# A change to a kernel

A Trainium2 kernel in raw Bass for eight cores. Each change is traced through the code before it is run; then its result is given, and at the end why.

## The inputs

From the reference program:

~~~python
kernel_name = 'mk_dlrm_tower_d1_rec_r8_9563c3'
~~~

The reference program's inputs, by name, type and shape, before any split over the cores:

~~~text
dense_ctx: float32 [2048, 16]
ids: int32 [2048, 39]
tbl_0: float32 [125000, 16]
tbl_1: float32 [125000, 16]
tbl_2: float32 [1250, 16]
tbl_3: float32 [12500, 16]
tbl_4: float32 [12500, 16]
tbl_5: float32 [12500, 16]
tbl_6: float32 [1000, 16]
tbl_7: float32 [125000, 16]
tbl_8: float32 [12500, 16]
tbl_9: float32 [125000, 16]
tbl_10: float32 [1250, 16]
tbl_11: float32 [1250, 16]
tbl_12: float32 [125000, 16]
tbl_13: float32 [1250, 16]
tbl_14: float32 [12500, 16]
tbl_15: float32 [125000, 16]
tbl_16: float32 [1000, 16]
tbl_17: float32 [125000, 16]
tbl_18: float32 [1250, 16]
tbl_19: float32 [125000, 16]
tbl_20: float32 [125000, 16]
tbl_21: float32 [1000, 16]
tbl_22: float32 [1250, 16]
tbl_23: float32 [12500, 16]
tbl_24: float32 [12500, 16]
tbl_25: float32 [1250, 16]
tbl_26: float32 [12500, 16]
tbl_27: float32 [1250, 16]
tbl_28: float32 [1250, 16]
tbl_29: float32 [1000, 16]
tbl_30: float32 [1250, 16]
tbl_31: float32 [125000, 16]
tbl_32: float32 [1250, 16]
tbl_33: float32 [12500, 16]
tbl_34: float32 [1250, 16]
tbl_35: float32 [1000, 16]
tbl_36: float32 [1250, 16]
tbl_37: float32 [1250, 16]
tbl_38: float32 [125000, 16]
W_top1: float32 [272, 512]
b_top1: float32 [512]
W_top2: float32 [512, 256]
b_top2: float32 [256]
W_top3: float32 [256, 1]
L0_rec_w0: float32 [39, 39, 128]
L0_rec_w1: float32 [39, 64, 128]
L0_rec_w2: float32 [39, 64, 128]
L0_rec_b0: float32 [128]
L0_rec_b1: float32 [128]
L0_rec_b2: float32 [128]
~~~

## The kernel

This version passes the check below.

~~~python
from collections import namedtuple
from contextlib import ExitStack
import concourse.bass as bass
from concourse import mybir
F32 = mybir.dt.float32
F32R = mybir.dt.float32r
I32 = mybir.dt.int32
ALU = mybir.AluOpType
ACT = mybir.ActivationFunctionType
AX_X = mybir.AxisListType.X
CORES = 8
P = 128
FIELDS = 39
D = 16
S = 128
HALF = S // 2
ROWS = 256
CHUNKS = 16
CHUNK_ROWS = [ROWS // CHUNKS] * CHUNKS
ROW0 = [sum(CHUNK_ROWS[:c]) for c in range(CHUNKS)]
RW = CHUNK_ROWS[0]
W = RW * D
JT = 3
T0 = 7
ROWS0 = JT * FIELDS
LAST0 = (JT - 1) * FIELDS
PARTS0 = [range(0, 4), range(4, T0)]
XROWS = 64
TK = 20
GT = 5
PARTS = TK // GT
SPLIT = [3, 2, 3, 2]
MAX_SPLIT = max(SPLIT)
SPLITS = sum(SPLIT)
WHOLES = TK - SPLITS
SPLIT_TILES = [(layer, part * GT + at) for layer in (1, 2) for part in range(PARTS) for at in range(SPLIT[part])]
WHOLE_TILES = [(layer, part * GT + at) for layer in (1, 2) for part in range(PARTS) for at in range(SPLIT[part], GT)]
PRODS = 5
HIGHS = 5
LOWS = 5
AHEAD = 3
FILLS = PARTS * GT // 2
SLOTS = AHEAD * PARTS
LAG = 2
STEP = P // RW
LOOKUPS = -(-FIELDS // STEP)
N_LOOKUPS = CHUNKS * LOOKUPS
LOOKUP0 = [c * LOOKUPS for c in range(CHUNKS)]
AGAIN = -(-(JT * T0 - 1) // STEP)
GATHER_FIRST = 3
GATHER_EACH = 16
WARM = 10
TOP_AT = 9
Group = namedtuple("Group", "layer chunk part")
def lookups(c):
    return [(f0, min(STEP, FIELDS - f0)) for f0 in range(0, FIELDS, STEP)]
SEL0 = STEP * LOOKUPS
SEL_W = HALF + FIELDS + SEL0
PICK_W = FIELDS + (JT - 1) * T0 + T0 - 1
PAIRED = HALF + FIELDS
SEL_PARTS = 7
def sequence():
    order = [Group(0, 0, part) for part in range(len(PARTS0))]
    for c in range(CHUNKS):
        order += [Group(1, c, part) for part in range(PARTS)]
        if c + 1 < CHUNKS:
            order += [Group(0, c + 1, part) for part in range(len(PARTS0))]
        if c:
            order += [Group(2, c - 1, part) for part in range(PARTS)]
    return order + [Group(2, CHUNKS - 1, part) for part in range(PARTS)]
GROUPS = sequence()
INDEX = {g: n for n, g in enumerate(GROUPS)}
def first_of(layer, c):
    return INDEX[Group(layer, c, 0)]
def last_of(layer, c):
    return INDEX[Group(layer, c, (len(PARTS0) if layer == 0 else PARTS) - 1)]
SUBS = [n for n, g in enumerate(GROUPS) if g.layer]
SUB_OF = {n: s for s, n in enumerate(SUBS)}
def subs_until(n):
    return sum(m <= n for m in SUBS)
def tiles_in(g):
    return len(PARTS0[g.part]) if g.layer == 0 else GT
def split_at(layer, part):
    return (layer - 1) * SPLITS + sum(SPLIT[:part])
def whole_at(layer, part):
    return (layer - 1) * WHOLES + sum(GT - many for many in SPLIT[:part])
def build(nc, dense_t_in, ids, table, w0_fwd, w0_swp, w12, small, wt1, wt2, out):
    H1 = wt1.shape[1]
    H2 = wt2.shape[1]
    M1, M2 = H1 // P, H2 // P
    ctx = ExitStack()
    with ctx:
        def sb(name, shape, dt=F32):
            return ctx.enter_context(nc.sbuf_tensor(name, shape, dt))
        def bank(name):
            return ctx.enter_context(nc.psum_tensor(name, [P, 512], F32))
        def sem(name):
            return ctx.enter_context(nc.semaphore(name))
        x0_rows = nc.dram_tensor("x0_rows", (CHUNKS * XROWS * W,), F32, kind="Internal")
        w0_sb = sb("w0_sb", [P, T0, S])
        w_whole = sb("w_whole", [P, 2 * WHOLES, S])
        w_high = sb("w_high", [P, 2 * SPLITS, S], F32R)
        w_low = sb("w_low", [P, 2 * SPLITS, S], F32R)
        ids_sb = sb("ids_sb", [P, 2, N_LOOKUPS], I32)
        rows_sb = sb("rows_sb", [P, N_LOOKUPS], I32)
        emb = sb("emb", [P, N_LOOKUPS, D])
        pair0 = sb("pair0", [P, 2, T0, W])
        x0_three = sb("x0_three", [P, 2, W])
        xh = sb("xh", [P, SLOTS, GT, W])
        prod = sb("prod", [P, PRODS, GT, W])
        high = sb("high", [P, HIGHS, MAX_SPLIT, W], F32R)
        low = sb("low", [P, LOWS, MAX_SPLIT, W], F32R)
        direct01 = sb("direct01", [P, 2, W])
        direct2 = sb("direct2", [P, 2, W])
        sum01 = sb("sum01", [P, ROWS])
        sum2 = sb("sum2", [P, ROWS])
        small_sb = sb("small_sb", [P, small.shape[1]])
        dense_t = sb("dense_t", [D, ROWS])
        wt1_sb = sb("wt1_sb", [P, 2, H1])
        wt1d_sb = sb("wt1d_sb", [D, H1])
        wt2_sb = sb("wt2_sb", [P, M1, H2])
        ident = sb("ident", [P, P])
        sel_sb = sb("sel_sb", [P, SEL_W + PICK_W + RW])
        x0_two = sb("x0_two", [PAIRED, W], F32R)
        h1 = pair0[:, 0, 0:M1, :]
        h2 = pair0[:, 0, M1:M1 + M2, :]
        y_sb = pair0[0:1, 1, 0, :]
        own_row = sel_sb[:, SEL_W + PICK_W:]
        bias_sb = small_sb[:, 0:3]
        bt1_sb = small_sb[:, 3:3 + M1]
        bt2_sb = small_sb[:, 3 + M1:3 + M1 + M2]
        wt3_sb = small_sb[:, 3 + M1 + M2:3 + M1 + 2 * M2].unsqueeze(2)
        PIECES = 2
        stage = [xh[:, 2 * PARTS + i].rearrange("p t w -> p (t w)")[:, 0:SPLITS * S]
                 .rearrange("p (t s) -> p t s", s=S) for i in range(PIECES)]
        placed = xh[:, PARTS]
        picks = low[0:PAIRED].rearrange("p s t w -> p (s t w)")
        pick_xh, pick_pair = picks[:, 0:TK * P], picks[:, TK * P:TK * P + (T0 + 1) * ROWS0]
        w0_swapped = prod[:, PRODS - 1].rearrange("p t w -> p (t w)")[:, 0:T0 * S].rearrange("p (t s) -> p t s", s=S)
        z0, z1, x0_ps, xk1 = bank("z0"), bank("z1"), bank("x0_ps"), bank("xk1")
        late = ctx.enter_context(nc.psum_tensor("z2_xk2", [P, 4 * 512], F32))
        z2 = [late[:, i * 512:(i + 1) * 512] for i in range(2)]
        xk2 = [late[:, i * 512:(i + 1) * 512] for i in range(2, 4)]
        fill_ps = [b[:, 0:2 * W] for b in (x0_ps, z1, xk1, z2[0], z2[1], xk2[0], xk2[1])]
        FILL_BANK = [0, 1, 2, 3, 4, 5, 6, 0, 3, 4]
        FIRST_FILLS = 3
        first_pairs = late[0:ROWS0, 0:T0 * W].rearrange("p (t w) -> p t w", w=W)
        h1_ps = [b[:, 0:ROWS] for b in (z0, z1, xk1, x0_ps)]
        h2_ps = [b[:, 0:ROWS] for b in xk2]
        y_ps = z0[0:1, ROWS:2 * ROWS]
        s_ids = [sem(f"ids_loaded{i}") for i in range(2)]
        s_rows = sem("table_rows_ready")
        s_w0 = sem("w0_loaded")
        s_stage = [sem(f"w_stage_loaded{i}") for i in range(PIECES)]
        s_whole = [sem(f"w_whole_loaded{layer}") for layer in (1, 2)]
        s_ident = sem("identity_made")
        s_selzero = sem("sel_zeroed")
        s_sel = sem("sel_made")
        s_pick = sem("pair_picks_ready")
        s_pickxh = sem("xh_picks_ready")
        s_gather0 = [sem(f"looked_up0_{n}") for n in range(LOOKUPS)]
        s_placed = sem("lookups_placed")
        s_x0col = sem("x0_columns")
        s_x0high = sem("x0_high_ready")
        s_x0low = sem("x0_low_ready")
        s_spread = sem("first_pairs_spread")
        s_three0 = sem("first_x0_three_ready")
        s_fillps = sem("xh_spread")
        s_fill = sem("xh_filled")
        s_small = sem("small_loaded")
        s_w0zero = sem("w0_zeroed")
        s_w0sum = sem("w0_summed")
        s_whigh = sem("w_high_ready")
        s_wlow = sem("w_low_ready")
        s_wzero = sem("w_whole_zeroed")
        s_gather = [sem(f"looked_up{c}") for c in range(CHUNKS)]
        s_x0 = [sem(f"x0_stored{i}") for i in range(2)]
        s_three = [sem(f"x0_three_loaded{i}") for i in range(2)]
        s_pair0 = [sem(f"pair0_loaded{i}") for i in range(2)]
        s_xh = [sem(f"xh_loaded{slot}") for slot in range(SLOTS)]
        s_x0ps = sem("x0_ps_ready")
        s_xk1 = sem("xk1_ready")
        s_xk2 = sem("xk2_ready")
        s_prod = sem("products_made")
        s_high = sem("highs_made")
        s_low = sem("lows_made")
        s_main = sem("groups_summed")
        s_lowsum = sem("lows_summed")
        s_z = [sem(f"z{layer}_read") for layer in range(3)]
        s_red01 = sem("direct01_reduced")
        s_red2 = sem("direct2_reduced")
        s_top = sem("top_weights_loaded")
        s_h1 = sem("h1_products")
        s_h1a = sem("h1_ready")
        s_h2 = sem("h2_products")
        s_h2a = sem("h2_ready")
        s_y = sem("y_products")
        s_ya = sem("y_ready")
        s_out = sem("out_stored")
        block = ctx.enter_context(nc.Block())
        def x0_at(c, field):
            return (c * XROWS + field) * W
        def xh_slot(c, part):
            return (c * PARTS + part) % SLOTS
        def xh_loads(c):
            return 2 * 16 * (c // AHEAD + (c % AHEAD > 0))
        def loads_of(c):
            return (c + 1) // 2
        def z_of(layer, c):
            return (z0, z1, z2[c % 2])[layer][:, 0:W]
        def prod_tiles(n):
            g = GROUPS[n]
            return prod[0:ROWS0 if g.layer == 0 else P, n % PRODS, 0:tiles_in(g), :]
        def prod_sub(s):
            many = SPLIT[GROUPS[SUBS[s]].part]
            return prod[:, SUBS[s] % PRODS, 0:many, :]
        def high_sub(s):
            return high[:, s % HIGHS, 0:SPLIT[GROUPS[SUBS[s]].part], :]
        def low_sub(s):
            return low[:, s % LOWS, 0:SPLIT[GROUPS[SUBS[s]].part], :]
        def piece(i):
            return slice(i * SPLITS, (i + 1) * SPLITS)
        @block.sync
        def _(sp):
            for i, some in enumerate((slice(0, LOOKUPS), slice(LOOKUPS, N_LOOKUPS))):
                sp.dma_start(ids_sb[:, :, some], ids[:, :, some]).then_inc(s_ids[i], 16)
            sp.dma_start(w0_sb[0:ROWS0], w0_fwd).then_inc(s_w0, 16)
            sp.dma_start(w0_swapped[0:ROWS0], w0_swp).then_inc(s_w0, 16)
            for n in range(LOOKUPS):
                sp.wait_ge(s_gather0[n], 16)
            def load_weights(i):
                sp.dma_start(stage[i], w12[:, piece(i), :]).then_inc(s_stage[i], 16)
                sp.dma_start(w_whole[:, i * WHOLES:(i + 1) * WHOLES, :],
                             w12[:, 2 * SPLITS + i * WHOLES:2 * SPLITS + (i + 1) * WHOLES, :]
                             ).then_inc(s_whole[i], 16)
            load_weights(0)
            def store_x0(c):
                sp.wait_ge(s_gather[c], 16 * LOOKUPS)
                full, used = LOOKUPS - 1, RW * lookups(c)[-1][1]
                for field, n0, n1, rows in ((0, 0, full, P), (0, full, LOOKUPS, used), (FIELDS, 0, AGAIN, P)):
                    sp.dma_start(bass.AP(x0_rows, x0_at(c, field) + n0 * P * D, [[D, rows], [P * D, n1 - n0], [1, D]]),
                                 emb[0:rows, LOOKUP0[c] + n0:LOOKUP0[c] + n1, :]).then_inc(s_x0[c % 2], 16)
            def wait_stored(c):
                sp.wait_ge(s_x0[c % 2], 16 * 3 * loads_of(c))
            def load_pair0(c):
                wait_stored(c)
                if c >= 2:
                    sp.wait_ge(s_prod, last_of(0, c - 2) + 1)
                    if c > 2:
                        sp.wait_ge(s_x0ps, c - 2)
                for j in range(JT):
                    sp.dma_start(x0_three[j * FIELDS:(j + 1) * FIELDS, c % 2, :],
                                 bass.AP(x0_rows, x0_at(c, 0), [[W, FIELDS], [1, W]])).then_inc(s_three[c % 2], 16)
                for j in range(JT):
                    sp.dma_start(pair0[j * FIELDS:(j + 1) * FIELDS, c % 2],
                                 bass.AP(x0_rows, x0_at(c, j * T0), [[W, FIELDS], [1, T0 * W]])
                                 ).then_inc(s_pair0[c % 2], 16)
            def load_xh(c, part):
                slot = xh_slot(c, part)
                for lo, field in ((0, 2 * part), (HALF, 2 * part + 1)):
                    sp.dma_start(xh[lo:lo + HALF, slot],
                                 bass.AP(x0_rows, x0_at(c, field * GT), [[0, HALF], [1, GT * W]])
                                 ).then_inc(s_xh[slot], 16)
            store_x0(1)
            load_weights(1)
            for c in range(1, AHEAD):
                load_pair0(c)
                store_x0(c + 1)
                sp.wait_ge(s_x0col, 1)
                if c == AHEAD - 1:
                    sp.wait_ge(s_wlow, PIECES)
                for part in range(PARTS):
                    load_xh(c, part)
            for c in range(3, CHUNKS):
                load_pair0(c)
                if c + 1 < CHUNKS:
                    store_x0(c + 1)
                for part in range(PARTS):
                    sp.wait_ge(s_prod, INDEX[Group(2, c - AHEAD, part)] + 1)
                    load_xh(c, part)
                if c == TOP_AT:
                    sp.dma_start(wt1_sb[:], wt1[0:2 * P, :].rearrange("(k p) m -> p k m", p=P)).then_inc(s_top, 16)
                    sp.dma_start(wt1d_sb[:], wt1[2 * P:2 * P + D, :]).then_inc(s_top, 16)
                    sp.dma_start(wt2_sb[:], wt2.rearrange("(k p) m -> p k m", p=P)).then_inc(s_top, 16)
            sp.wait_ge(s_ya, 1)
            sp.dma_start(out.rearrange("b o -> o b"), y_sb).then_inc(s_out, 16)
            sp.wait_ge(s_out, 16)
        @block.gpsimd
        def _(pool):
            def look_up(at):
                pool.indirect_dma_start(emb[:, at, :], None, table,
                                        bass.IndirectOffsetOnAxis(ap=rows_sb[:, at:at + 1], axis=0)
                                        ).then_inc(s_gather[at // LOOKUPS] if at >= LOOKUPS else s_gather0[at], 16)
            pool.memset(ident[:], 0.0).then_inc(s_ident, 1)
            pool.wait_ge(s_ident, 1)
            pool.affine_select(ident[:], ident[:], [[-1, P]], ALU.not_equal, 1.0, base=0, channel_multiplier=1
                               ).then_inc(s_ident, 1)
            for i, some in enumerate((slice(0, LOOKUPS), slice(LOOKUPS, N_LOOKUPS))):
                pool.wait_ge(s_ids[i], 16)
                pool.tensor_tensor(rows_sb[:, some], ids_sb[:, 0, some], ids_sb[:, 1, some], ALU.add).then_inc(s_rows, 1)
                pool.wait_ge(s_rows, i + 1)
                for n in range(some.start, min(some.stop, GATHER_FIRST * LOOKUPS)):
                    look_up(n)
            at = GATHER_FIRST * LOOKUPS
            for s in range(len(SUBS)):
                pool.wait_ge(s_high, s + 1)
                if s == 0:
                    pool.wait_ge(s_fillps, FILLS)
                if s >= LOWS:
                    pool.wait_ge(s_lowsum, s - LOWS + 1)
                pool.tensor_tensor(low_sub(s), prod_sub(s), high_sub(s).bitcast(F32), ALU.subtract).then_inc(s_low, 1)
                if at < N_LOOKUPS and (s < GATHER_EACH or s % (2 * PARTS) < LOOKUPS):
                    look_up(at)
                    at += 1
        @block.scalar
        def _(act):
            act.wait_ge(s_ids[0], 16)
            act.dma_start(small_sb[:], small).then_inc(s_small, 16)
            act.dma_start(dense_t[:], dense_t_in).then_inc(s_small, 16)
            act.wait_ge(s_sel, SEL_PARTS)
            def pick_from(first, pattern):
                return bass.AP(sel_sb, SEL_W + first, [[SEL_W + PICK_W + RW, PAIRED]] + pattern)
            act.activation(pick_pair[:, 0:ROWS0].rearrange("p (j f) -> p j f", f=FIELDS),
                           pick_from(0, [[0, JT], [1, FIELDS]]), ACT.Copy).then_inc(s_pick, 1)
            act.activation(pick_pair[:, ROWS0:].rearrange("p (t j f) -> p t j f", j=JT, f=FIELDS),
                           pick_from(0, [[1, T0], [T0, JT], [1, FIELDS]]), ACT.Copy).then_inc(s_pick, 1)
            for part in range(PARTS):
                act.activation(pick_xh[:, part * GT * P:(part + 1) * GT * P]
                               .rearrange("p (t h k) -> p t h k", h=2, k=HALF),
                               pick_from(2 * part * GT, [[1, GT], [GT, 2], [0, HALF]]), ACT.Copy).then_inc(s_pickxh, 1)
            def fill(i):
                act.wait_ge(s_fillps, i + 1)
                act.activation(xh[:, 0:PARTS].rearrange("p s t w -> p (s t w)")[:, 2 * i * W:2 * (i + 1) * W],
                               fill_ps[FILL_BANK[i]], ACT.Copy).then_inc(s_fill, 1)
            def split_weights(i):
                act.wait_ge(s_stage[i], 16)
                act.activation(w_high[:, piece(i), :], stage[i], ACT.Copy).then_inc(s_whigh, 1)
            act.wait_ge(s_x0col, 1)
            act.activation(x0_two[:], z1[0:PAIRED, 0:W], ACT.Copy).then_inc(s_x0high, 1)
            act.wait_ge(s_spread, 1)
            act.activation(x0_three[0:ROWS0, 0, :], x0_ps[0:ROWS0, 0:W], ACT.Copy).then_inc(s_three0, 1)
            for i in range(FIRST_FILLS):
                fill(i)
            split_weights(0)
            act.wait_ge(s_small, 2 * 16)
            def relu(dst, layer, c, lo, hi):
                return act.activation(dst, z_of(layer, c)[lo:hi], ACT.Relu, bias=bias_sb[lo:hi, layer:layer + 1])
            def copy_x0(c):
                act.wait_ge(s_three[c % 2], 16 * JT * loads_of(c))
                act.wait_ge(s_prod, last_of(0, c - 1) + 1)
                if c == 1:
                    act.wait_ge(s_fill, FILLS)
                act.activation(x0_ps[0:ROWS0, 0:W], x0_three[0:ROWS0, c % 2, :], ACT.Copy).then_inc(s_x0ps, 1)
            def activate0(c):
                act.wait_ge(s_main, last_of(0, c) + 1)
                if c == 0:
                    act.wait_ge(s_fill, FIRST_FILLS)
                else:
                    act.wait_ge(s_prod, last_of(1, c - 1) + 1)
                relu(xk1[0:HALF, 0:W], 0, c, 0, HALF)
                relu(xk1[HALF:S, 0:W], 0, c, 0, HALF).then_inc(s_xk1, 1)
                if c >= 2:
                    act.wait_ge(s_red01, c - 1)
                relu(direct01[0:HALF, c % 2, :], 0, c, HALF, S).then_inc(s_z[0], 1)
            def activate1(c):
                act.wait_ge(s_lowsum, subs_until(last_of(1, c)))
                if c >= 2:
                    act.wait_ge(s_prod, last_of(2, c - 2) + 1)
                relu(xk2[c % 2][0:HALF, 0:W], 1, c, 0, HALF)
                relu(xk2[c % 2][HALF:S, 0:W], 1, c, 0, HALF).then_inc(s_xk2, 1)
                relu(direct01[HALF:S, c % 2, :], 1, c, HALF, S).then_inc(s_z[1], 1)
            def activate2(c):
                act.wait_ge(s_lowsum, subs_until(last_of(2, c)))
                if c >= 2:
                    act.wait_ge(s_red2, c - 1)
                relu(direct2[:, c % 2, :], 2, c, 0, S).then_inc(s_z[2], 1)
            for n, g in enumerate(GROUPS):
                if g.layer:
                    s = SUB_OF[n]
                    act.wait_ge(s_prod, n + 1)
                    if s >= HIGHS:
                        act.wait_ge(s_main, SUBS[s - HIGHS] + 1)
                        act.wait_ge(s_low, s - HIGHS + 1)
                    act.activation(high_sub(s), prod_sub(s), ACT.Copy).then_inc(s_high, 1)
                for c in range(CHUNKS):
                    if c and n == first_of(0, c) - (3 if c > 1 else 1):
                        copy_x0(c)
                    if n == min(last_of(0, c) + LAG, first_of(1, c) - 1):
                        activate0(c)
                        if c == 0:
                            for i in range(FIRST_FILLS, FILLS):
                                fill(i)
                    if c == 0 and n == last_of(1, 0):
                        split_weights(1)
                    if n == min(last_of(1, c) + LAG + 2, first_of(2, c) - 1):
                        activate1(c)
                    if n == min(last_of(2, c) + LAG + 2, len(GROUPS) - 1):
                        activate2(c)
            for m in range(M1):
                act.wait_ge(s_h1, m + 1)
                act.activation(h1[:, m, :], h1_ps[m], ACT.Relu, bias=bt1_sb[:, m:m + 1]).then_inc(s_h1a, 1)
            for m in range(M2):
                act.wait_ge(s_h2, m + 1)
                act.activation(h2[:, m, :], h2_ps[m], ACT.Relu, bias=bt2_sb[:, m:m + 1]).then_inc(s_h2a, 1)
            act.wait_ge(s_y, 1)
            act.activation(y_sb, y_ps, ACT.Copy).then_inc(s_ya, 1)
        @block.vector
        def _(dve):
            def place(n):
                rows = P if n < LOOKUPS - 1 else RW * lookups(0)[-1][1]
                dve.wait_ge(s_gather0[n], 16)
                dve.tensor_tensor(placed[0:rows, n, :].rearrange("p (b d) -> p b d", d=D),
                                  emb[0:rows, n, :].unsqueeze(1).broadcast_to([rows, RW, D]),
                                  own_row[0:rows].unsqueeze(2).broadcast_to([rows, RW, D]), ALU.mult
                                  ).then_inc(s_placed, 1)
            def low_weights(i):
                dve.wait_ge(s_whigh, i + 1)
                dve.tensor_tensor(w_low[:, piece(i), :], stage[i], w_high[:, piece(i), :].bitcast(F32),
                                  ALU.subtract).then_inc(s_wlow, 1)
                dve.wait_ge(s_whole[i], 16)
                dve.memset(w_whole[HALF:P, (i + 1) * WHOLES - 1, :], 0.0).then_inc(s_wzero, 1)
            dve.memset(sel_sb[:], 0.0).then_inc(s_selzero, 1)
            dve.wait_ge(s_selzero, 1)
            dve.wait_ge(s_ident, 2)
            for dst, groups in ((own_row, "p (g b) -> p b g"), (sel_sb[:, SEL0:SEL0 + STEP], "p (g b) -> p g b"),
                                (sel_sb[:, SEL0 + HALF:SEL0 + HALF + STEP], "p (g b) -> p g b")):
                dve.tensor_reduce(dst, ident[:].rearrange(groups, b=RW), AX_X, ALU.add).then_inc(s_sel, 1)
            for lo, hi in ((0, HALF), (HALF, PAIRED)):
                for at in range(0, PICK_W, FIELDS):
                    many = min(FIELDS, PICK_W - at)
                    dve.tensor_copy(sel_sb[lo:hi, SEL_W + at:SEL_W + at + many], ident[lo:hi, lo:lo + many]
                                    ).then_inc(s_sel, 1)
            dve.wait_ge(s_sel, SEL_PARTS)
            for n in range(LOOKUPS):
                place(n)
            dve.wait_ge(s_x0high, 1)
            dve.tensor_tensor(x0_two[HALF:PAIRED], z1[HALF:PAIRED, 0:W], x0_two[HALF:PAIRED].bitcast(F32),
                              ALU.subtract).then_inc(s_x0low, 1)
            dve.wait_ge(s_w0, 32)
            dve.memset(w0_swapped[0:FIELDS, 0, :], 0.0).then_inc(s_w0zero, 1)
            dve.wait_ge(s_w0zero, 1)
            dve.tensor_tensor(w0_sb[0:ROWS0], w0_sb[0:ROWS0], w0_swapped[0:ROWS0], ALU.add).then_inc(s_w0sum, 1)
            dve.wait_ge(s_w0sum, 1)
            def multiply(n):
                g = GROUPS[n]
                many = tiles_in(g)
                if g.layer == 0 and g.chunk == 0:
                    dve.wait_ge(s_spread, 2 + g.part)
                    dve.wait_ge(s_three0, 1)
                    tiles = PARTS0[g.part]
                    rows, one = ROWS0, first_pairs[:, tiles[0]:tiles[0] + many, :]
                    other = x0_three[0:ROWS0, 0, :]
                elif g.layer == 0:
                    dve.wait_ge(s_pair0[g.chunk % 2], 16 * JT * loads_of(g.chunk))
                    dve.wait_ge(s_x0ps, g.chunk)
                    tiles = PARTS0[g.part]
                    rows, one = ROWS0, pair0[0:ROWS0, g.chunk % 2, tiles[0]:tiles[0] + many, :]
                    other = x0_ps[0:ROWS0, 0:W]
                else:
                    slot = xh_slot(g.chunk, g.part)
                    rows, one = P, xh[:, slot]
                    if g.chunk:
                        dve.wait_ge(s_xh[slot], xh_loads(g.chunk))
                    else:
                        dve.wait_ge(s_fill, -(-GT * (g.part + 1) // 2))
                    dve.wait_ge((None, s_xk1, s_xk2)[g.layer], g.chunk + 1)
                    other = (None, xk1, xk2[g.chunk % 2])[g.layer][:, 0:W]
                if n >= PRODS:
                    dve.wait_ge(s_main, n - PRODS + 1)
                    if subs_until(n - PRODS):
                        dve.wait_ge(s_low, subs_until(n - PRODS))
                dve.tensor_tensor(prod_tiles(n), one, other.unsqueeze(1).broadcast_to([rows, many, W]),
                                  ALU.mult).then_inc(s_prod, 1)
            def reduce01(c):
                dve.wait_ge(s_z[0], c + 1)
                dve.wait_ge(s_z[1], c + 1)
                dve.tensor_reduce(sum01[:, ROW0[c]:ROW0[c] + RW],
                                  direct01[:, c % 2, :].rearrange("s (b d) -> s b d", d=D), AX_X, ALU.add
                                  ).then_inc(s_red01, 1)
            def reduce2(c):
                dve.wait_ge(s_z[2], c + 1)
                dve.tensor_reduce(sum2[:, ROW0[c]:ROW0[c] + RW],
                                  direct2[:, c % 2, :].rearrange("s (b d) -> s b d", d=D), AX_X, ALU.add
                                  ).then_inc(s_red2, 1)
            for n in range(len(GROUPS)):
                multiply(n)
                if n == last_of(0, 0):
                    low_weights(0)
                if n == last_of(1, 0):
                    low_weights(1)
                for c in range(CHUNKS):
                    if n == min(last_of(1, c) + LAG + 5, len(GROUPS) - 1):
                        reduce01(c)
                    if n == min(last_of(2, c) + LAG + 5, len(GROUPS) - 1):
                        reduce2(c)
        @block.tensor
        def _(pe):
            def sum_main(n):
                g = GROUPS[n]
                acc = z_of(g.layer, g.chunk)
                first = g.part == 0
                free = g.chunk - 1 if g.layer == 2 else g.chunk
                if first and free > 0:
                    pe.wait_ge(s_z[g.layer], free)
                pe.wait_ge(s_prod, n + 1)
                if g.layer == 0:
                    for at, t in enumerate(PARTS0[g.part]):
                        rows = LAST0 if t == T0 - 1 else ROWS0
                        mm = pe.matmul(acc, w0_sb[0:rows, t, :], prod_tiles(n)[0:rows, at, :],
                                       start=first, stop=t == T0 - 1)
                        first = False
                    mm.then_inc(s_main, 1)
                    return
                many = GT - SPLIT[g.part]
                if g.chunk == 0 and first:
                    pe.wait_ge(s_wzero, g.layer)
                    pe.wait_ge(s_wlow, g.layer)
                for at in range(many):
                    pe.matmul(acc, w_whole[:, whole_at(g.layer, g.part) + at, :],
                              prod_tiles(n)[:, SPLIT[g.part] + at, :], start=first, stop=False)
                    first = False
                s = SUB_OF[n]
                pe.wait_ge(s_high, s + 1)
                for at in range(SPLIT[g.part]):
                    for w in (w_high, w_low):
                        mm = pe.matmul(acc, w[:, split_at(g.layer, g.part) + at, :], high_sub(s)[:, at, :],
                                       start=False, stop=False)
                mm.then_inc(s_main, 1)
            def sum_lows(n):
                g = GROUPS[n]
                if g.layer == 0:
                    return
                s = SUB_OF[n]
                pe.wait_ge(s_low, s + 1)
                for at in range(SPLIT[g.part]):
                    mm = pe.matmul(z_of(g.layer, g.chunk), w_high[:, split_at(g.layer, g.part) + at, :],
                                   low_sub(s)[:, at, :], start=False,
                                   stop=g.part == PARTS - 1 and at == SPLIT[g.part] - 1)
                mm.then_inc(s_lowsum, 1)
            def mlp_dense():
                pe.wait_ge(s_small, 2 * 16)
                pe.wait_ge(s_top, 3 * 16)
                pe.wait_ge(s_z[0], CHUNKS)
                pe.wait_ge(s_z[1], CHUNKS)
                for m in range(M1):
                    pe.matmul(h1_ps[m], wt1d_sb[:, m * P:(m + 1) * P], dense_t[:], start=True, stop=False)
            def spread(dst, picked):
                return pe.matmul(dst, picked, x0_two[:], start=True, stop=True)
            def fill(i):
                for at in range(2):
                    t = 2 * i + at
                    mm = spread(fill_ps[FILL_BANK[i]][:, at * W:(at + 1) * W], pick_xh[:, t * P:(t + 1) * P])
                mm.then_inc(s_fillps, 1)
            pe.wait_ge(s_pick, 2)
            pe.wait_ge(s_sel, SEL_PARTS)
            for _ in range(WARM):
                pe.matmul(xk1[0:ROWS0], pick_pair[:, 0:ROWS0], pick_pair[:, 0:512], start=True, stop=True)
            for n in range(LOOKUPS):
                pe.wait_ge(s_placed, n + 1)
                rows = P if n < LOOKUPS - 1 else RW * lookups(0)[-1][1]
                mm = pe.matmul(z1[0:PAIRED, 0:W], sel_sb[0:rows, SEL0 - n * STEP:SEL0 - n * STEP + PAIRED],
                               placed[0:rows, n, :], start=n == 0, stop=n == LOOKUPS - 1)
            mm.then_inc(s_x0col, 1)
            pe.wait_ge(s_x0low, 1)
            spread(x0_ps[0:ROWS0, 0:W], pick_pair[:, 0:ROWS0]).then_inc(s_spread, 1)
            for tiles in PARTS0:
                for t in tiles:
                    mm = spread(first_pairs[:, t, :], pick_pair[:, (t + 1) * ROWS0:(t + 2) * ROWS0])
                mm.then_inc(s_spread, 1)
            pe.wait_ge(s_pickxh, PARTS)
            for i in range(FIRST_FILLS):
                if FILL_BANK[i] == 0:
                    pe.wait_ge(s_three0, 1)
                fill(i)
            pe.wait_ge(s_w0sum, 1)
            for part in range(len(PARTS0)):
                sum_main(part)
                for i in range(FIRST_FILLS + 2 * part, FIRST_FILLS + 2 * (part + 1)):
                    fill(i)
            for i in range(FIRST_FILLS + 2 * len(PARTS0), FILLS):
                pe.wait_ge(s_fill, FILL_BANK.index(FILL_BANK[i]) + 1)
                fill(i)
            for n, g in enumerate(GROUPS):
                if n == first_of(2, CHUNKS - 1):
                    for late in range(n - LAG, n):
                        sum_lows(late)
                    mlp_dense()
                if n > last_of(0, 0):
                    sum_main(n)
                if n >= LAG and not first_of(2, CHUNKS - 1) <= n < first_of(2, CHUNKS - 1) + LAG:
                    sum_lows(n - LAG)
            for late in range(len(GROUPS) - LAG, len(GROUPS)):
                sum_lows(late)
            pe.wait_ge(s_red01, CHUNKS)
            for m in range(M1):
                pe.matmul(h1_ps[m], wt1_sb[:, 0, m * P:(m + 1) * P], sum01[:], start=False, stop=False)
            pe.wait_ge(s_red2, CHUNKS)
            for m in range(M1):
                cols = slice(m * P, (m + 1) * P)
                pe.matmul(h1_ps[m], wt1_sb[:, 1, cols], sum2[:], start=False, stop=True).then_inc(s_h1, 1)
            for m in range(M2):
                for k in range(M1):
                    pe.wait_ge(s_h1a, k + 1)
                    mm = pe.matmul(h2_ps[m], wt2_sb[:, k, m * P:(m + 1) * P], h1[:, k, :],
                                   start=k == 0, stop=k == M1 - 1)
                mm.then_inc(s_h2, 1)
            for k in range(M2):
                pe.wait_ge(s_h2a, k + 1)
                mm = pe.matmul(y_ps, wt3_sb[:, k, :], h2[:, k, :], start=k == 0, stop=k == M2 - 1)
            mm.then_inc(s_y, 1)
def kernel(**inputs):
    import numpy as np
    import concourse.bacc as bacc
    from concourse.bass_utils import run_bass_kernel_spmd
    inputs = {name: np.ascontiguousarray(a) for name, a in inputs.items()}
    tables = [inputs[f"tbl_{f}"] for f in range(FIELDS)]
    starts = np.cumsum([0] + [t.shape[0] for t in tables[:-1]])
    batch_row = np.zeros((P, N_LOOKUPS), np.int64)
    field = np.zeros((P, N_LOOKUPS), np.int64)
    for c in range(CHUNKS):
        for n, (f0, many) in enumerate(lookups(c)):
            p = np.arange(P) % (CHUNK_ROWS[c] * many)
            batch_row[:, LOOKUP0[c] + n] = ROW0[c] + p % CHUNK_ROWS[c]
            field[:, LOOKUP0[c] + n] = f0 + p // CHUNK_ROWS[c]
    i = np.arange(ROWS0)
    t = np.arange(T0)
    here = np.broadcast_to((i % FIELDS)[:, None], (ROWS0, T0))
    there = (here + T0 * (i // FIELDS)[:, None] + t[None, :]) % FIELDS
    w0 = inputs["L0_rec_w0"]
    h = 2 * GT * (np.arange(TK) // GT) + np.arange(TK) % GT + GT * (np.arange(P) // HALF)[:, None]
    tile_row = np.minimum(h, FIELDS - 1) * HALF + np.arange(P)[:, None] % HALF
    tiles = {layer: inputs[f"L0_rec_w{layer}"].reshape(FIELDS * HALF, S)[tile_row] for layer in (1, 2)}
    w12 = np.stack([tiles[layer][:, t] for layer, t in SPLIT_TILES + WHOLE_TILES], axis=1)
    offsets = starts[field].astype(inputs["ids"].dtype)
    shared = {
        "table": np.concatenate(tables, axis=0),
        "w0_fwd": np.ascontiguousarray(w0[here, there]),
        "w0_swp": np.ascontiguousarray(w0[there, here]),
        "w12": np.ascontiguousarray(w12),
        "small": np.ascontiguousarray(np.concatenate([inputs[name].reshape(-1, P) for name in (
            "L0_rec_b0", "L0_rec_b1", "L0_rec_b2", "b_top1", "b_top2", "W_top3")]).T),
        **{name: inputs[name] for name in ("W_top1", "W_top2")},
    }
    maps = []
    for core in range(CORES):
        own = slice(core * ROWS, (core + 1) * ROWS)
        maps.append({"dense_t": np.ascontiguousarray(inputs["dense_ctx"][own].T),
                     "ids": np.stack([inputs["ids"][own][batch_row, field], offsets], axis=1), **shared})
    nc = bacc.Bacc("TRN2", target_bir_lowering=False, num_devices=CORES)
    aps = [nc.dram_tensor(f"in_{name}_dram", a.shape, mybir.dt.from_np(a.dtype), kind="ExternalInput").ap()
           for name, a in maps[0].items()]
    out = nc.dram_tensor("out_0_dram", (ROWS, 1), F32, kind="ExternalOutput").ap()
    build(nc, *aps, out)
    r = run_bass_kernel_spmd(nc, [{f"in_{name}_dram": a for name, a in m.items()} for m in maps],
                             core_ids=list(range(CORES)))
    return np.concatenate([r.results[core]["out_0_dram"] for core in range(CORES)], axis=0)
~~~

## The check

Each version is built for the chip and then run in the instruction-level simulator with its race detector on. The run must end, and the outputs must be finite and agree with the reference within bounds. A version can fail by a data race, a semaphore race, a deadlock, NaN or inf, wrong values, a read of memory that it has not written, or a refusal by the build. The simulator fills memory that was never written with NaN and refuses most reads of bytes that still belong to an earlier tile.

## Change 1, to the kernel above

~~~diff
--- before.py
+++ after.py
@@ -47,9 +47,10 @@
 N_LOOKUPS = CHUNKS * LOOKUPS
 LOOKUP0 = [c * LOOKUPS for c in range(CHUNKS)]
 AGAIN = -(-(JT * T0 - 1) // STEP)
-GATHER_FIRST = 3
+GATHER_FIRST = 18
 GATHER_EACH = 16
-WARM = 10
+WARM = 24
+BRIDGE = 20
 TOP_AT = 9
 Group = namedtuple("Group", "layer chunk part")
 def lookups(c):
@@ -63,10 +64,11 @@
     order = [Group(0, 0, part) for part in range(len(PARTS0))]
     for c in range(CHUNKS):
         order += [Group(1, c, part) for part in range(PARTS)]
-        if c + 1 < CHUNKS:
-            order += [Group(0, c + 1, part) for part in range(len(PARTS0))]
-        if c:
-            order += [Group(2, c - 1, part) for part in range(PARTS)]
+        after = [Group(0, c + 1, part) for part in range(len(PARTS0))] if c + 1 < CHUNKS else []
+        if c == 1:
+            order += [Group(2, 0, part) for part in range(2)] + after + [Group(2, 0, part) for part in range(2, PARTS)]
+        else:
+            order += after + [Group(2, c - 1, part) for part in range(PARTS if c else 0)]
     return order + [Group(2, CHUNKS - 1, part) for part in range(PARTS)]
 GROUPS = sequence()
 INDEX = {g: n for n, g in enumerate(GROUPS)}
@@ -226,14 +228,14 @@
                 sp.dma_start(ids_sb[:, :, some], ids[:, :, some]).then_inc(s_ids[i], 16)
             sp.dma_start(w0_sb[0:ROWS0], w0_fwd).then_inc(s_w0, 16)
             sp.dma_start(w0_swapped[0:ROWS0], w0_swp).then_inc(s_w0, 16)
-            for n in range(LOOKUPS):
-                sp.wait_ge(s_gather0[n], 16)
             def load_weights(i):
                 sp.dma_start(stage[i], w12[:, piece(i), :]).then_inc(s_stage[i], 16)
                 sp.dma_start(w_whole[:, i * WHOLES:(i + 1) * WHOLES, :],
                              w12[:, 2 * SPLITS + i * WHOLES:2 * SPLITS + (i + 1) * WHOLES, :]
                              ).then_inc(s_whole[i], 16)
-            load_weights(0)
+            sp.wait_ge(s_gather0[1], 16)
+            for i in range(PIECES):
+                load_weights(i)
             def store_x0(c):
                 sp.wait_ge(s_gather[c], 16 * LOOKUPS)
                 full, used = LOOKUPS - 1, RW * lookups(c)[-1][1]
@@ -262,14 +264,14 @@
                                  bass.AP(x0_rows, x0_at(c, field * GT), [[0, HALF], [1, GT * W]])
                                  ).then_inc(s_xh[slot], 16)
             store_x0(1)
-            load_weights(1)
             for c in range(1, AHEAD):
                 load_pair0(c)
-                store_x0(c + 1)
                 sp.wait_ge(s_x0col, 1)
                 if c == AHEAD - 1:
                     sp.wait_ge(s_wlow, PIECES)
                 for part in range(PARTS):
+                    if part == PARTS // 2:
+                        store_x0(c + 1)
                     load_xh(c, part)
             for c in range(3, CHUNKS):
                 load_pair0(c)
@@ -299,9 +301,9 @@
                 pool.wait_ge(s_ids[i], 16)
                 pool.tensor_tensor(rows_sb[:, some], ids_sb[:, 0, some], ids_sb[:, 1, some], ALU.add).then_inc(s_rows, 1)
                 pool.wait_ge(s_rows, i + 1)
-                for n in range(some.start, min(some.stop, GATHER_FIRST * LOOKUPS)):
+                for n in range(some.start, min(some.stop, GATHER_FIRST)):
                     look_up(n)
-            at = GATHER_FIRST * LOOKUPS
+            at = GATHER_FIRST
             for s in range(len(SUBS)):
                 pool.wait_ge(s_high, s + 1)
                 if s == 0:
@@ -551,10 +553,11 @@
                     t = 2 * i + at
                     mm = spread(fill_ps[FILL_BANK[i]][:, at * W:(at + 1) * W], pick_xh[:, t * P:(t + 1) * P])
                 mm.then_inc(s_fillps, 1)
+            pe.wait_ge(s_ident, 2)
+            for _ in range(WARM):
+                pe.matmul(xk1[:, 0:P], ident[:], ident[:], start=True, stop=True)
             pe.wait_ge(s_pick, 2)
             pe.wait_ge(s_sel, SEL_PARTS)
-            for _ in range(WARM):
-                pe.matmul(xk1[0:ROWS0], pick_pair[:, 0:ROWS0], pick_pair[:, 0:512], start=True, stop=True)
             for n in range(LOOKUPS):
                 pe.wait_ge(s_placed, n + 1)
                 rows = P if n < LOOKUPS - 1 else RW * lookups(0)[-1][1]
@@ -580,6 +583,8 @@
             for i in range(FIRST_FILLS + 2 * len(PARTS0), FILLS):
                 pe.wait_ge(s_fill, FILL_BANK.index(FILL_BANK[i]) + 1)
                 fill(i)
+            for _ in range(BRIDGE):
+                pe.matmul(z1[:, 0:P], ident[:], ident[:], start=True, stop=True)
             for n, g in enumerate(GROUPS):
                 if n == first_of(2, CHUNKS - 1):
                     for late in range(n - LAG, n):
~~~

### Trace

1. The hunks, in order.
- `GATHER_FIRST` 3 becomes 18 and now counts lookups, not chunks. `WARM` becomes 24 and `BRIDGE = 20` is new.
- `sequence()`: at c == 1 the two layer-0 groups of chunk 2 move between parts 0-1 and parts 2-3 of layer 2, chunk 0.
- SP: the five `s_gather0` waits become one, and both `load_weights` run at once (`stage`, `w_whole`, `s_stage`, `s_whole`).
- SP: `load_weights(1)` leaves its old place, and `store_x0(c + 1)` moves to part 2 of the loop for c = 1, 2.
- Pool: the up-front lookup bound and `at`.
- PE: warm-up reads `ident` and writes `xk1[:, 0:P]`.
- PE: bridge matmuls write `z1[:, 0:P]` after the fills.

2. Gather counts. STEP = 128/16 = 8, LOOKUPS = 5, N_LOOKUPS = 80. The up-front loop issues 0..4, then `range(5, min(80, 18))` = 5..17, and `at = 18`. None is skipped or repeated. The old value was 3*5 = 15, so every lookup now goes out no later in the Pool's order. Chunk 3 needs 15..19, of which 18 and 19 go out at s = 0 and s = 1. The first 16 subs bring `at` to 34, and 5 of each 8 later subs supply the other 46. `s_gather[3]` still gets five increments of 16 and is awaited only at 80. The Trainium skill does not give a limit for 18 gathers in flight as such; 15 were in flight before.

3. Group indices. 0-1 L0c0; 2-5 L1c0; 6-7 L0c1; 8-11 L1c1; 12-13 L2c0 parts 0-1; 14-15 L0c2; 16-17 L2c0 parts 2-3; 18-21 L1c2; 22-23 L0c3; 24-27 L2c1. From there the period is 10, up to 148-151 L1c15, 152-155 L2c14, 156-159 L2c15. At c == 0, `range(PARTS if c else 0)` is empty. The order of the subs is unchanged; only their n differ. Each group occurs once.

4. SP's early part. Do the removed waits protect anything? Chunk 0's `emb` is read by DVE in `place`, behind `s_gather0[n]`. SP's `store_x0(1)` reads lookups 5..9 behind `s_gather[1]` at 80. So nothing on SP reads the chunk-0 lookups. `stage[1]` is slot 9 of `xh`, 10*128 = 1280 words, exactly GT*W = 5*256. Fills write slots 0..3 and `placed` is slot 4. The first other writer of slots 8..11 is `load_xh(2, part)`, behind `sp.wait_ge(s_wlow, PIECES)`, which follows both reads of both stages. The two halves of `w_whole` are disjoint and each has its own semaphore. This closes.

5. Moved `store_x0`. For c = 1: `load_pair0(1)` waits `s_x0[1]` at 48, then xh parts 0 and 1, then `store_x0(2)` (gathers 10..14, all up front), then parts 2 and 3. At c = 2, `wait_stored(2)` needs `s_x0[0]` at 48, from the store just issued. `store_x0(3)` raises `s_x0[1]` from 48 towards 96 only after the wait at 48 passed on the same queue. Chunk regions of `x0_rows` are 64*W words apart and a store ends at field 62, so none overlap.

6. Can SP hang? `s_wlow` = 2 comes from DVE after multiply(5), which needs `split_weights(1)` on ACT at n = 5. In that iteration c = 0 is visited before c = 1, so the split precedes `copy_x0(1)`. That split needs `s_stage[1]`, loaded early now. `store_x0(3)` needs lookups 18 and 19, which Pool issues at s = 0 and 1 after `s_fillps` at 10 and the highs; none of these needs SP's later loads. DVE n = 20 needs chunk 2 part 2, which follows this store. No cycle.

7. Warm-up. `pe.wait_ge(s_ident, 2)` follows both Pool writes; Pool itself waits at 1 between them, and `ident` is never written later. The operands are fp32 [128,128] and the output is 128 columns of one bank, which is legal. The next xk1 writer is PE's own fill 2, and ACT first writes xk1 after `s_fill` reaches 3. The `s_pick` and `s_sel` waits still precede the spreads.

8. Bridge on z1. Does anything still read z1? `x0_two` on ACT and its DVE subtract are covered by `s_x0low`. Fill 1 used bank 1, read by ACT's fill(1). Before the bridge PE waits at i = 7, 8, 9 for `s_fill` >= 1, 4, 5, so ACT's read is past. Those counts need ACT's activate0(0), waiting on `s_main` 2, which PE has already issued, so no cycle. The next use is sum_main(2) with `start=True`; the PSUM page of the Trainium skill says the first matmul clears the bank's bits and overwrites, so bridge values do not leak. sum_main(2) is on PE, whose matmuls complete in order. Neither DVE nor ACT touches z1 meanwhile.

9. ACT around the new order. `copy_x0(2)` runs at n = 14-3 = 11, waiting `s_prod` 8 (L0c1 read out) and `s_three[0]` 48. DVE n = 14 needs `s_x0ps` 2, so it is behind that. activate1(1) runs at min(15, 23) = 15 and needs `s_lowsum` 8, that is sum_lows(11) at PE n = 13, whose prod 13 and high 13 ACT has already passed. activate0(2) runs at min(17, 17) = 17 and needs `s_main` 16, `s_prod` 12 and `s_red01` 1. reduce01(0) is at DVE n = 12, behind activate1(0) at ACT n = 9. DVE n = 18 needs `s_xk1` 3, given at ACT 17. No cycle.

10. activate2(0) runs at 21, needing sum_lows(17) at PE n = 19. sum_main(19) needs high 19, which ACT has done. reduce01(1) at DVE 18 needs `s_z[1]` 2 from ACT 15. The next writer of direct01 slot 1, activate0(3), waits `s_red01` 2. All close.

11. PSUM groups interleaved. L2c0 accumulates in z2[0] with n = 14, 15 in z0 between. The banks differ, so z0's start does not clear z2[0]'s bits; part 0 alone starts. sum_lows(12), (13), (16), (17) run at PE n = 14, 15, 18, 19, and only (17) has stop. z0's restart at 14 waits `s_z[0]` 2 (ACT n = 7), and z1's at 18 waits `s_z[1]` 2.

12. Slots and reloads. DVE n = 16 reuses prod slot 1 after `s_main` 12 and `s_low` subs_until(11) = 8. ACT n = 16 is s = 10, waiting `s_main` SUBS[5]+1 = 10 and `s_low` 6. `load_xh(3, part)` waits `s_prod` 13, 14, 17, 18, after L2c0's last reads of slots 0..3. None of n = 16, 17 needs chunk 3. `load_pair0(4)` waits `s_prod` 16 and `s_x0ps` 2, so the chunk-2 readers and semaphore waits have passed. At the end, first_of(2, 15) = 156 and sum_lows(154), (155) run early as before.

13. No fault was found. The riskiest new access is the bridge writing z1 after ACT's fill read; `pe.wait_ge(s_fill, FILL_BANK.index(FILL_BANK[i]) + 1)`, reaching 5, closes it. The forecast is a pass, with the larger number of outstanding gathers as the remaining uncertainty.

Verdict before the run: it passes the check (chance of passing: 88 in 100).

### Result

The version passed the check. It also gave the right result on a Trainium2 chip.

## Why change 1 passed

A near version failed with a data race:

~~~text
PsumBankConflict: PSUM bank conflict (core 0): PE WRITE(z2_xk2) and the earlier Activation READ(z2_xk2) both use PSUM bank 7, partitions 0-31, and nothing orders them: the earlier instruction is Activation instruction #21 and engine PE is only synchronized with Activation instructions through #19.
Prior Instruction I-1104 : ACT Activation wait:S[xh_spread]>=7 out=[dt.float32@xh_set+3072:[[15360, 128], [1, 512]]] in=[dt.float32@z2_xk2_set+1536:[[2048, 128], [1, 512]], 0, 1, 0] func=ActivationFunctionType.Copy  update:S[xh_filled]++1
[cut]
~~~

From that version to this one:

~~~diff
--- before.py
+++ after.py
@@ -51,5 +51,5 @@
 GATHER_EACH = 16
 WARM = 24
-BRIDGE = 10
+BRIDGE = 20
 TOP_AT = 9
 Group = namedtuple("Group", "layer chunk part")
@@ -585,5 +585,5 @@
                 fill(i)
             for _ in range(BRIDGE):
-                pe.matmul(xk2[1][0:ROWS0], pick_pair[:, 0:ROWS0], pick_pair[:, 0:512], start=True, stop=True)
+                pe.matmul(z1[:, 0:P], ident[:], ident[:], start=True, stop=True)
             for n, g in enumerate(GROUPS):
                 if n == first_of(2, CHUNKS - 1):
~~~

The place most easily broken is the bridge: matmuls PE issues straight after the last fill, into a bank that ACT may still be copying out. In this version they write `z1[:, 0:P]`. `fill_ps[1]` is z1, and only fill 1 uses it; ACT reads it in `fill(1)`. Before the bridge PE runs `pe.wait_ge(s_fill, FILL_BANK.index(FILL_BANK[i]) + 1)` for i = 7, 8, 9, with values 1, 4 and 5. The 5 covers ACT's fills 0 to 4, so z1 is free. Its earlier readers are covered by `pe.wait_ge(s_x0low, 1)`, and the next group starts with `start=True`.

The near version wrote `xk2[1][0:ROWS0]` instead. That is `fill_ps[6]`, which fill 6 fills and ACT reads once `s_fillps` reaches 7. The message names that read: `wait:S[xh_spread]>=7`, output offset 3072 = 6*512, input offset 1536 = the fourth bank of `z2_xk2`. Five fills are known done, so fill 4 is #19 and fill 6 is #21, which PE does not wait for. The rule, from the message and the PSUM page of the Trainium skill: two engines' accesses to one bank and quadrant must be ordered.

The trace in hindsight. The forecast was right. Step 8 decided it: it found that the waits reach 5 and that fill 1 is z1's last foreign reader. One small falsehood there: "Those counts need ACT's activate0(0)". The count 1 needs only `fill(0)`, which ACT runs before `activate0(0)`; 4 and 5 do need it, and the no-cycle finding stands. The other recounts hold: 18 + 16 = 34 lookups with 46 left, groups 0 to 159, `s_lowsum` 8, reload waits 13, 14, 17, 18. The doubt about 18 gathers in flight is settled for this kernel: the simulator and the chip run both gave the right result.

To carry over. When filler matmuls are added to keep PE busy, list the last reader on another engine of the PSUM bank they write, and check that a wait already passed on PE reaches that reader's count, not merely an earlier count of the same semaphore.
